# A change to a kernel

A Trainium2 kernel in raw Bass. Each change is traced through the code before it is run; then its result is given, and at the end why.

## The inputs

From the reference program:

~~~python
kernel_name = 'mk_gnn_resnorm_d4_gnn_r16_14e615'
~~~

The reference program's inputs, by name, type and shape:

~~~text
x: float32 [3125, 128]
src: int32 [53125]
dst: int32 [53125]
edge_attr_64: float32 [53125, 64]
edge_type_4: int32 [53125]
edge_weight: float32 [53125]
node_type_3: int32 [3125]
L0_gnn_W_R: float32 [4, 256, 128]
L0_gnn_b_R: float32 [4, 128]
L0_gnn_W_Q: float32 [4, 128, 128]
L0_gnn_b_Q: float32 [4, 128]
L0_gnn_W_K: float32 [4, 128, 128]
L0_gnn_b_K: float32 [4, 128]
L0_gnn_W_V: float32 [4, 128, 128]
L0_gnn_b_V: float32 [4, 128]
L0_gnn_a_w: float32 [256, 1]
L0_gnn_a_b: float32 [1]
L1_gnn_W1: float32 [320, 128]
L1_gnn_b1: float32 [128]
L1_gnn_W2: float32 [128, 128]
L1_gnn_b2: float32 [128]
L1_gnn_Wn: float32 [128, 128]
L1_gnn_bn: float32 [128]
L1_gnn_gamma: float32 [128]
L1_gnn_beta: float32 [128]
L2_gnn_global_context: float32 [64]
L2_gnn_Wk: float32 [3, 128, 128]
L2_gnn_Wq: float32 [3, 128, 128]
L2_gnn_Wv: float32 [3, 128, 128]
L2_gnn_rel_att: float32 [8, 16, 16]
L2_gnn_rel_msg: float32 [8, 16, 16]
L2_gnn_rel_pri: float32 [8]
L2_gnn_Wa: float32 [3, 128, 128]
L2_gnn_skip: float32 [3]
L2_gnn_ln_g: float32 [128]
L2_gnn_ln_b: float32 [128]
L2_gnn_film_w: float32 [64, 256]
L2_gnn_film_b: float32 [256]
~~~

## The kernel

This version passes the check below. Parts that the changes do not touch are left out, as marked.

~~~python
from contextlib import ExitStack
import concourse.bass as bass
from concourse import mybir
from concourse.alu_op_type import AluOpType as ALU
ACT = mybir.ActivationFunctionType
AX = mybir.AxisListType
F32 = mybir.dt.float32
I32 = mybir.dt.int32
P = 128
N = 3125
D = 128
E = 53125
J = 4
GE = J * P
Q = -(-E // GE)
T = Q * J
R = 4
H, DH = 8, 16
# ... lines 19 to 32 left out
GN = KN * P
NG = -(-N // GN)
CH = 13
NCH = Q // CH
RING = 2 * CH
NODES = NG * GN
REACH = 64
NEAR = 16
NEAR_KEYS = NEAR * R
TCOLS = NEAR + 2
# ... lines 43 to 49 stand in the diff
          L1_gnn_gamma, L1_gnn_beta, L2_gnn_global_context, L2_gnn_Wk, L2_gnn_Wq, L2_gnn_Wv,
          L2_gnn_rel_att, L2_gnn_rel_msg, L2_gnn_rel_pri, L2_gnn_Wa, L2_gnn_skip, L2_gnn_ln_g,
          L2_gnn_ln_b, L2_gnn_film_w, L2_gnn_film_b, out):
    top = ExitStack()
    def dram(name, shape, dt=F32):
        return nc.dram_tensor(name, shape, dt, kind="Internal").ap()
    x_pad = dram("x_padded", [NP, D])
    x_last = dram("x_last", [NODES + 4 * P, D])
# ... lines 58 to 62 left out
    msg_window = dram("msg_dst_table", [NODES + 4 * P, D])
    kv_table = dram("kv_table", [NG * GN, 2 * D])
    q_window = dram("q_table", [NODES + 4 * P, D])
    near_row = dram("group_offsets", [Q, GE])
# ... lines 67 to 73 stand in the diff
        return top.enter_context(nc.sbuf_tensor(name, shape, dt))
    ident = sb("ident", [P, P])
    iota = sb("iota", [P, R * P])
    ones = sb("ones", [P, P])
    rel_idx = sb("rel_idx", [P, T], I32)
    src_idx = sb("src_idx", [P, T], I32)
    tile_part_t = sb("tile_part_t", [P, T])
# ... lines 81 to 87 stand in the diff
    marks = sb("marks", [P, REACH + 2])
    tile_marks = sb("tile_marks", [P, TCOLS])
    x_sb = sb("x_sb", [P, NG, KN, D])
    def window_bases(engines, q):
# ... lines 92 to 94 left out
    def lay_out(src_t, w_t, near_t, part_t):
        with ExitStack() as ctx:
            def tmp(name, shape, dt=F32):
                return ctx.enter_context(nc.sbuf_tensor(name, shape, dt))
            def sem(name):
                return ctx.enter_context(nc.semaphore(name))
            src_i, dst_i, typ_i = (tmp(n, [Q, GE], I32) for n in ("src_i", "dst_i", "typ_i"))
            w_s, src_s, dst_s, typ_s, dl_s, key_s, idx_s = (tmp(n, [Q, GE]) for n in
# ... lines 103 to 109 stand in the diff
            edge_nodes, split, shift = tmp("edge_nodes", [Q, 2]), tmp("split", [Q, 4]), tmp("shift", [Q, 2])
            before, after = tmp("before", [P, P]), tmp("after", [P, P])
            ends = tmp("ends", [Q, 2, H])
            rows = tmp("rows", [H, 2, Q])
            zero_x = tmp("zero_x", [P, D])
# ... lines 115 to 124 stand in the diff
            last = E - (Q - 1) * GE
            with nc.Block() as block:
                @block.gpsimd
                def _(pool):
                    pool.memset(src_i[:, :], 0).then_inc(zeros_set, 1)
                    pool.memset(dst_i[:, :], N).then_inc(zeros_set, 1)
# ... lines 131 to 139 left out
                    pool.affine_select(out=ident[:, :], in_=ident[:, :], compare_op=ALU.not_equal, fill=1.0,
                                       base=0, pattern=[[-1, P]], channel_multiplier=1).then_inc(made, 1)
                    pool.affine_select(out=before[:, :], in_=before[:, :], compare_op=ALU.not_equal, fill=1.0,
                                       base=1, pattern=[[-1, P]], channel_multiplier=1).then_inc(made, 1)
                    pool.affine_select(out=after[:, :], in_=after[:, :], compare_op=ALU.not_equal, fill=1.0,
                                       base=-1, pattern=[[-1, P]], channel_multiplier=1).then_inc(made, 1)
# ... lines 146 to 159 left out
                def _(sp):
# ... lines 161 to 176 left out
                    sp.wait_ge(stored, 16)
                    sp.dma_start(base_sb[:, :], base_row.rearrange("(a t) -> a t", a=1)).then_inc(stored, 16)
                    sp.wait_ge(numbers, 3)
                    sp.dma_start(type_row, typ_s[:, :]).then_inc(stored, 16)
                    sp.wait_ge(keyed, 3)
                    sp.dma_start(key_row, key_s[:, :]).then_inc(stored, 16)
                    sp.wait_ge(near, 1)
# ... lines 184 to 190 stand in the diff
                def _(dve):
                    tiles = lambda a: a[:, :].rearrange("q (j e) -> q j e", e=P)
                    dve.wait_ge(edges_in, 16 * 12)
                    dve.tensor_copy(base_i[:, :], dst_i[:, ::P]).then_inc(based, 1)
                    dve.tensor_copy(dst_s[:, :], dst_i[:, :]).then_inc(numbers, 1)
# ... lines 196 to 201 stand in the diff
                    dve.tensor_copy(ends[:, 1, :], dst_s[:, GE - 1:GE].to_broadcast([Q, H])).then_inc(shifted, 1)
                    dve.tensor_scalar(near_s[:, :], dst_s[:, :], dst_s[:, 0:1], None, ALU.subtract).then_inc(near, 1)
                    dve.wait_ge(numbers, 3)
                    dve.scalar_tensor_tensor(out=idx_s[:, :], in0=src_s[:, :], scalar=float(R), in1=typ_s[:, :],
                                             op0=ALU.mult, op1=ALU.add).then_inc(keyed, 1)
                    dve.tensor_tensor(tiles(dl_s), tiles(dst_s), tiles(dst_s)[:, :, 0:1].to_broadcast([Q, J, P]),
                                      ALU.subtract).then_inc(keyed, 1)
                    dve.wait_ge(keyed, 2)
                    dve.scalar_tensor_tensor(out=key_s[:, :], in0=dl_s[:, :], scalar=float(R), in1=typ_s[:, :],
                                             op0=ALU.mult, op1=ALU.add).then_inc(keyed, 1)
# ... lines 212 to 217 stand in the diff
                    dve.tensor_scalar(shift[:, 1:2], near_s[:, GE - 1:GE], LAST, -1.0, ALU.subtract, ALU.mult).then_inc(near, 1)
                    dve.wait_ge(beside, 1)
# ... lines 220 to 243 left out
                    dve.tensor_copy(rows[:, :, :], ps_row).then_inc(joined, 1)
                    dve.memset(cont[:, :], 0.0).then_inc(joined, 1)
                    dve.memset(through[:, :], 0.0).then_inc(joined, 1)
                    dve.tensor_reduce(reach[:, :], ps_top, AX.X, ALU.max).then_inc(reached, 1)
                    dve.wait_ge(joined, 3)
                    dve.tensor_tensor(cont[:, 1:Q], rows[:, 0, 1:Q], rows[:, 1, 0:Q - 1], ALU.is_equal).then_inc(joined, 1)
                    dve.tensor_tensor(through[:, 1:Q + 1], rows[:, 0, :], rows[:, 1, :], ALU.is_equal).then_inc(joined, 1)
# ... lines 251 to 257 stand in the diff
                    dve.tensor_copy(wide[:, 0:2], reach[:, :]).then_inc(reached, 1)
                    dve.wait_ge(reached, 2 * NG + 1)
                    dve.tensor_copy(wide[:, 3:4], spread[:, :]).then_inc(reached, 1)
# ... lines 261 to 266 stand in the diff
                        dve.tensor_copy(to[:, :].rearrange("p (q j) -> p j q", j=J), ps[n][:, :, :]).then_inc(numbers, 1)
                    dve.wait_ge(numbers, 4)
                    dve.tensor_copy(src_idx[:, :], src_t[:, :]).then_inc(numbers, 1)
# ... lines 270 to 275 left out
                def _(pe):
                    def turn(n, frm):
                        for j in range(J):
                            mm = pe.transpose(ps[n][:, j, :], frm[:, j * P:(j + 1) * P], ident[0:Q, 0:Q])
                        mm.then_inc(turned, 1)
                    pe.wait_ge(made, 6)
                    pe.wait_ge(shifted, 1)
# ... lines 283 to 288 stand in the diff
                    turn(2, src_s)
                    turn(3, idx_s)
                    pe.wait_ge(shifted, 4)
                    pe.wait_ge(near, 6)
                    for n in range(2):
                        pe.transpose(ps_row[:, n, :], ends[:, n, :], ident[0:Q, 0:Q])
# ... lines 295 to 300 stand in the diff
                    turn(5, tile_part_s)
    def rows_of(table, g, width):
        flat = table.rearrange("(a k) f -> a (k f)", k=K4)
# ... lines 304 to 306 left out
    def scope(ctx, tag, slots=2):
        taken = []
        def sem(name):
            taken.append(nc.alloc_semaphore(f"{tag}_{name}"))
            return taken[-1]
# ... lines 312 to 315 left out
        return (lambda name, shape, dt=F32: ctx.enter_context(nc.sbuf_tensor(f"{tag}_{name}", shape, dt)),
                lambda name, shape: ctx.enter_context(nc.psum_tensor(f"{tag}_{name}", shape, F32)),
                sem,
                lambda name, n=slots: [sem(f"{name}{s}") for s in range(n)])
    def near_or_far(eng, program):
        reach = nc.values_load(wide[0:1, 1:2], engines=[eng.engine], min_val=0, max_val=GE - 1,
# ... lines 322 to 326 left out
    def as_spread(eng, program):
        reach = nc.values_load(wide[0:1, 3:4], engines=[eng.engine], min_val=0, max_val=GE,
# ... lines 329 to 333 left out
    def tiles_and_spread(eng, program):
        reach = nc.values_load(wide[0:1, 5:6], engines=[eng.engine], min_val=0, max_val=J * GE,
# ... lines 336 to 340 left out
    def by_bucket(eng, program):
        reach = nc.values_load(wide[0:1, 4:5], engines=[eng.engine], min_val=0, max_val=GE,
                               skip_runtime_bounds_check_because="every node has an edge of its own")
        with eng.If(reach < 2):
# ... lines 345 to 352 stand in the diff
        with eng.Else():
            program(GE // P, P, False)
    def group_base_of(engine, q):
        return nc.values_load(base_sb[0:1, bass.ds(q * J, 1)], engines=[engine], min_val=0, max_val=N,
                              skip_runtime_bounds_check_because="dst is a node")
    def hold(eng, semaphore, count):
        if not (isinstance(count, int) and count <= 0):
            eng.wait_ge(semaphore, count)
# ... lines 361 to 366 left out
        for table in tables:
            for a in range(NODES, table.shape[0], P):
                sp.dma_start(table[a:a + P, :], zeros[:, :]).then_inc(stored, 16)
    def rel_tables(u_cols, agg, share, parts, by_edge):
        with ExitStack() as ctx:
            tmp, psum, sem, pair = scope(ctx, "t0")
# ... lines 373 to 393 left out
            with nc.Block() as block:
                @block.sync
                def _(sp):
                    def load(g):
                        hold(sp, turned, g - 1)
                        sp.dma_start(xg[:, g % 2, :, :].rearrange("p k f -> p (k f)"), node_rows(x_pad, g)).then_inc(x_in[g % 2], 16)
# ... lines 400 to 521 left out
    def rel_layer(u_cols, agg, share, parts):
        with ExitStack() as ctx:
            tmp, psum, sem, pair = scope(ctx, "e0")
            GS, SLOTS, WS, KS, SS, AHEAD = 6, CH + 8, 3, 2, 2, CH + 8
            gathered = tmp("gathered", [P, GS, J, 2 * D])
            rel = tmp("rel", [P, SLOTS, J, D])
            keys, window = tmp("keys", [NEAR_KEYS, KS, GE]), tmp("window", [NEAR_KEYS, WS, J, D])
            spread = tmp("spread", [NEAR_KEYS, SS, GE])
# ... lines 530 to 533 left out
            pen_c = tmp("pen_c", [CROWS, GE + 1])
            ex, run, total = (tmp(n, [CROWS, GE]) for n in ("ex", "run", "total"))
# ... lines 536 to 549 left out
            h, y, rows = tmp("h", [P, KN, D]), tmp("y", [P, KN, D]), tmp("rows", [P, 2, KN, D])
# ... lines 551 to 565 left out
            links_in, cleared, set_up = sem("links_in"), sem("cleared"), sem("set_up")
# ... lines 567 to 572 left out
            JOIN, PARTS, N_WEIGHTS = 15, 13, 3 + J
# ... lines 574 to 617 left out
                def load(q):
                    bases = window_bases([sp.engine], q)
                    hold(sp, parted_keys, nw * (q - KS + 1))
                    sp.dma_start(keys[:, q % KS, :], key_row[q:q + 1, :].broadcast_to([NEAR_KEYS, GE])).then_inc(keys_in[q % KS], 16)
                    for w in range(nw):
                        at = nw * q + w
                        hold(sp, expanded, at - WS + 1)
                        for j in range(J):
                            sp.dma_start(window[:, at % WS, j, :], rel_window[bass.ds(bases[j] * R + w * NEAR_KEYS, NEAR_KEYS), :]).then_inc(win_in[at % WS], 16)
# ... lines 627 to 656 left out
                def expand(q):
                    for w in range(nw):
                        at = nw * q + w
                        pe.wait_ge(win_in[at % WS], 16 * J * (at // WS + 1))
                        pe.wait_ge(spread_made, at + 1)
                        if w == 0:
                            hold(pe, joined, q - 2)
                        for j in range(J):
                            mm = pe.matmul(ps_r[q % 3][:, j, :], spread[:, at % SS, j * P:(j + 1) * P], window[:, at % WS, j, :],
                                           start=(w == 0 and (nw == 1 or j == 0)), stop=(w == nw - 1), skip_group_check=True)
                        mm.then_inc(expanded, 1)
# ... lines 668 to 800 left out
                def spread_out(q, w):
                    at = nw * q + w
                    act.wait_ge(keys_in[q % KS], 16 * (q // KS + 1))
                    hold(act, spread_made, at)
                    hold(act, expanded, at - SS + 1)
                    act.activation(spread[:, at % SS, :], keys[:, q % KS, :], ACT.Abs, bias=key_lane[0:NEAR_KEYS, w:w + 1]).then_inc(parted_keys, 1)
                    act.wait_ge(parted_keys, at + 1)
                    act.activation(spread[:, at % SS, :], spread[:, at % SS, :], ACT.Relu, bias=1.0, scale=-1.0).then_inc(spread_made, 1)
# ... lines 809 to 1199 left out
    def messages(agg1, below, bucket):
        with ExitStack() as ctx:
            tmp, psum, sem, pair = scope(ctx, "e1")
            GS, WS, HS = 6, 4, 6
# ... lines 1204 to 1262 left out
                def load(q):
                    base = group_base_of(sp.engine, q)
                    hold(sp, sides_mm, nw * (q - HS + 1))
                    hold(sp, a_mm, nw * (q - HS + 1))
                    s = q % HS
                    if q < Q - 1:
                        sp.dma_start(mixed[:, s, :, REACH:REACH + REL], edge_attr_64[q * GE:(q + 1) * GE, :].rearrange("(j p) f -> p j f", p=P)).then_inc(attr_in[s], 16)
                    else:
                        sp.dma_start(mixed[0:rest, s, full, REACH:REACH + REL], edge_attr_64[E - rest:E, :]).then_inc(tail_in, 16)
                        sp.wait_ge(tail_in, 16)
                        sp.dma_start(mixed[:, s, 0:full, REACH:REACH + REL],
                                     edge_attr_64[q * GE:q * GE + full * P, :].rearrange("(j p) f -> p j f", p=P)).then_inc(attr_in[s], 16)
                    for w in range(nw):
                        at = nw * q + w
                        hold(sp, sides_mm, at - WS + 1)
                        sp.dma_start(lhs[0:REACH, at % WS, :], msg_window[bass.ds(base + w * REACH, REACH), :]).then_inc(win_in[at % WS], 16)
# ... lines 1279 to 1420 left out
            def act_program(act, nw, early):
# ... lines 1422 to 1487 left out
            def dve_program(dve, nw, early):
# ... lines 1489 to 1495 left out
                def bias(q):
# ... lines 1497 to 1499 left out
                def add(q):
                    base = group_base_of(dve.engine, q)
# ... lines 1502 to 1600 left out
            with nc.Block() as block:
# ... lines 1602 to 1614 left out
                def _(dve):
                    as_spread(dve, lambda nw, early: dve_program(dve, nw, early))
    def head_and_rows(agg2, parts, below, bucket, first_bucket, bucket_base):
# ... lines 1618 to 1624 stand in the diff
            SOFT_AT = [AT[c + 1] for c in range(PARTS)]
# ... lines 1626 to 1636 stand in the diff
                (("apart", H), ("mine_of", H), ("below_of", H), ("head_of", H), ("place_of", CH)))
            ends = tmp("ends", [H, 4, Q])
            onehot, weighted = tmp("onehot", [P, 2, J, REACH + 2]), tmp("weighted", [P, 2, J, D])
# ... lines 1640 to 1657 left out
            TU, RS, PIECE = 2 * J, 6, 4
# ... lines 1659 to 1672 left out
            ps_q = [psum(f"ps_q{s}", [P, J, D]) for s in range(2)]
# ... lines 1674 to 1679 left out
            ps_p = ps_j[0:Q, 0:2 * D].rearrange("q (n f) -> q n f", f=D)
            ps_w = ps_j[0:Q, 2 * D:2 * D + 2 * H].rearrange("q (n h) -> q n h", h=H)
# ... lines 1682 to 1688 stand in the diff
            SAID, BASES = 4, 4 * (Q // PIECE)
            links_in = sem("links_in")
            distant, spread_made, expanded, taken, reduced, weighed, marked, marked_far, summed, parted, added = (sem(n) for n in
                ("distant", "spread_made", "expanded", "taken", "reduced", "weighed", "marked", "marked_far", "summed", "parted", "added"))
            apart_made = sem("apart_made")
            rows_turned, soft, exped, back_turned, attn_ready, ends_laid, ends_mm, ends_out = (sem(n) for n in
                ("rows_turned", "soft", "exped", "back_turned", "attn_ready", "ends_laid", "ends_mm", "ends_out"))
            linked, step, j_exped, at_nodes, parts_turned, joint_mm, joined = (sem(n) for n in
                ("linked", "step", "j_exped", "at_nodes", "parts_turned", "joint_mm", "joined"))
            weights_in, pre, sig, film_mm, h_mm, kept, blended, stat, aggr, eps, rooted, flipped, shaped = (sem(n) for n in
# ... lines 1699 to 1705 stand in the diff
            total_at = []
            for p in range(Q):
# ... lines 1708 to 1723 left out
            def numbers(early):
                return {which: n for n, which in enumerate(x for t in range(first_row(early) + Q) for x in expansions(t, early))}
# ... lines 1726 to 1728 left out
            def count_of(t, early):
                s0 = first_row(early)
# ... lines 1731 to 1736 stand in the diff
                    eng.wait_ge(weighed, before + 1)
                else:
                    eng.wait_ge(sent[v % RING], 16 * J * len(range(Q + (v - Q) % RING, v, RING)))
            def softening(t, lag):
                return SOFT_AT.index(t - lag) if t - lag in SOFT_AT else None
            def pool_program(pool):
                for q in range(Q):
                    hold(pool, weighed, q - RING + 1)
                    hold(pool, expanded, q - 4)
                    pool.nop(nofuse=True)
# ... lines 1747 to 1753 stand in the diff
                    slot = (Q + q) % RING
                    pool.wait_ge(taken, number[True, q] + 1)
                    pool.wait_ge(expanded, number[True, min(q + 1, Q - 1)] + 1)
                    pool.wait_ge(tagged, q + 1)
                    pool.wait_ge(placed, q // 2 + 1)
                    pool.nop(nofuse=True)
                    for j in range(J):
                        pool.indirect_dma_start(in_order, bass.IndirectOffsetOnAxis(ap=row[:, q // 2 % RS, q % 2 * J + j:q % 2 * J + j + 1], axis=0),
                                                kv[:, slot, j, 0:D + 1], None).then_inc(sent[slot], 16)
                for slot in range(RING):
                    pool.wait_ge(sent[slot], 16 * J * len([q for q in range(Q) if (Q + q) % RING == slot]))
# ... lines 1765 to 1789 stand in the diff
                    for to, frm, n in ((ln_g, L2_gnn_ln_g, D), (ln_b, L2_gnn_ln_b, D), (film, L2_gnn_film_b, 2 * D)):
                        sp.dma_start(to, across(frm, n)).then_inc(weights_in, 16)
                    sp.dma_start(film_w, L2_gnn_film_w).then_inc(weights_in, 16)
                    sp.dma_start(context[:, :], L2_gnn_global_context.rearrange("(c a) -> c a", a=1)).then_inc(weights_in, 16)
                    sp.dma_start(types[:, :, :], type_pad[0:NG * GN].rearrange("(g p k) -> p g k", p=P, k=KN)).then_inc(weights_in, 16)
# ... lines 1795 to 1798 left out
                for t, ps, g, part in turns(early):
# ... lines 1800 to 1811 left out
                    for c in range(1, PARTS):
                        if t == AT[c] + min(SIZES[c] - 1, 9):
                            links(c)
                for t in sorted(late):
# ... lines 1816 to 1830 stand in the diff
                    s = u % 2
                    flat = lambda a: a.rearrange("p b t -> p (b t)")
# ... lines 1833 to 1867 left out
                def rows(c):
# ... lines 1869 to 1899 left out
                def join(g):
# ... lines 1901 to 1904 left out
                    for n in range(2):
                        pe.matmul(ps_n[n][:, 0:GN // 2], joint[0:W, :], at_node[0:W, n * (GN // 2):(n + 1) * (GN // 2)], start=True, stop=True).then_inc(joint_mm, 1)
                def products(g, a):
                    pe.wait_ge(joined, 2 * (g + 1))
                    for k in range(a, min(a + 2, KN)):
                        hold(pe, blended, NT * (KN * g + k - 1))
                        pe.matmul(ps_n[k % 2][:, 0:NT * D], of_nodes(agg2, g, k), wa[:, :, :].rearrange("f t c -> f (t c)"), start=True, stop=True).then_inc(h_mm, 1)
                blocks = 0
# ... lines 1913 to 1919 stand in the diff
                    if c is not None:
                        rows(c)
# ... lines 1922 to 1940 left out
                        join(g)
                    if part in (7, 9, 11):
# ... lines 1943 to 1957 stand in the diff
                        far = act.activation(onehot[:, p % 2, j, :], marks[:, :], ACT.Abs, bias=part_t[:, p * J + j:p * J + j + 1], scale=-1.0)
                    far.then_inc(apart_made, 1)
                    act.wait_ge(apart_made, p + 1)
                    act.activation(onehot[:, p % 2, :, :], onehot[:, p % 2, :, :], ACT.Relu, bias=1.0, scale=-1.0).then_inc(marked, 1)
# ... lines 1962 to 1980 left out
                def second_root(g):
                    act.wait_ge(eps2, g + 1)
# ... lines 1983 to 1989 stand in the diff
                    if part == 13:
                        first_root(g)
# ... lines 1992 to 1998 stand in the diff
                    else:
# ... lines 2000 to 2012 left out
            def dve_program(dve, nw, gw, early):
                number = numbers(early)
# ... lines 2015 to 2087 left out
                def add(p):
                    base = group_base_of(dve.engine, p)
                    for w in range(nw):
# ... lines 2091 to 2098 left out
                        if w == 0:
                            dve.tensor_copy(parts[:, :, :].rearrange("p q n -> p (q n)")[:, 2 * p + 1:2 * p + 3], ps_a[at % 2][:, gw:gw + 2]).then_inc(parted, 1)
                        dve.tensor_tensor(agg2[:, to], agg2[:, to], ps_a[at % 2][:, 0:gw], ALU.add).then_inc(added, 1)
# ... lines 2102 to 2108 stand in the diff
                    dve.wait_ge(soft, at + 1)
                    dve.tensor_tensor_scan(total[:, ::-1], pen_c[:, GE:0:-1], run[:, ::-1], -BIG, ALU.add, ALU.max).then_inc(soft, 1)
                    dve.wait_ge(soft, at + 2)
                    dve.tensor_tensor(ex[:, :], rows, total[:, :], ALU.subtract).then_inc(soft, 1)
                    hold(dve, ends_laid, c)
                    dve.tensor_copy(row_ends[:, 0:2], total[:, 0:GE:GE - 1]).then_inc(soft, 1)
# ... lines 2115 to 2129 stand in the diff
                                      place_of[:, :].unsqueeze(1).to_broadcast([ROWS, 4, CH]), ALU.mult).then_inc(ends_laid, 1)
                def take_ends(c):
                    dve.wait_ge(ends_mm, c + 1)
                    dve.tensor_copy(ends[:, :, AT[c]:AT[c + 1]], ps_e[:, :, 0:SIZES[c]]).then_inc(ends_out, 1)
# ... lines 2134 to 2351 left out
            with nc.Block() as block:
                @block.gpsimd
                def _(pool):
# ... lines 2355 to 2370 stand in the diff
            RS, HS, AS, SIDE, FORE = 6, 8, 4, 2 * BUCKET, 4
            PER = 4
            rows = tmp("rows", [P, RS, PER, J, D + 1])
# ... lines 2374 to 2376 left out
            bias, y, z = (tmp(n, [P, 2, KN, D]) for n in ("bias", "y", "z"))
# ... lines 2378 to 2382 left out
            cleared, moved, shifted, marked, distant, marked_a, summed, added, n_mm, own_made, mixed, stat, aggr, eps, rooted, flipped, normed = (sem(n) for n in
                ("cleared", "moved", "shifted", "marked", "distant", "marked_a", "summed", "added", "n_mm", "own_made", "mixed", "stat", "aggr", "eps", "rooted",
                 "flipped", "normed"))
            stored = pair("stored")
# ... lines 2387 to 2399 left out
            def sync_program(sp, nw, early):
                def load(c):
                    hold(sp, summed, nw * PER * (c - RS + 1))
                    sp.dma_start(rows[:, c % RS, :, :, :].rearrange("p g j f -> p g (j f)"),
                                 in_order[c * PER * GE:(c + 1) * PER * GE, :].rearrange("(g p j) f -> p g (j f)", p=P, j=J)).then_inc(rows_in[c % RS], 16)
                def store(g):
                    sp.wait_ge(normed, g + 1)
                    for a, b in ((0, P),) if g < NG - 1 else ((0, left // 16 * 16), (left // 16 * 16, left)):
                        sp.dma_start(out[g * GN + a * KN:g * GN + b * KN, :].rearrange("(a k) f -> a (k f)", k=KN),
                                     z[a:b, g % 2, :, :].rearrange("p k f -> p (k f)")).then_inc(stored[g % 2], 16)
                late = {}
                for t, g, part in turns(early):
                    if part == 3:
                        late[t + RS * PER] = g
                    if t in late:
                        store(late.pop(t))
                    if t % PER == 0 and t < Q:
                        load(t // PER)
                for t in sorted(late):
                    store(late[t])
                sp.wait_ge(stored[0], 16 * (-(-NG // 2) + 1))
                sp.wait_ge(stored[1], 16 * (NG // 2))
            def pe_program(pe, nw, early):
                def total_up(q):
                    for w in range(nw):
                        at = nw * q + w
                        by_v, by_s = marks_of(q, nw)
                        if by_scalar(q, nw):
                            pe.wait_ge(marked_a, by_s + 1)
                        else:
                            pe.wait_ge(marked, by_v + w + 1)
                        hold(pe, added, at - AS + 1)
                        for j in range(J):
                            mm = pe.matmul(ps_a[at % AS][:, :], rows[:, q // PER % RS, q % PER, j, 0:D], onehot[:, at % HS, j, :], start=(j == 0), stop=(j == J - 1))
                        mm.then_inc(summed, 1)
                def update(g):
                    pe.wait_ge(added, nw * (min(READY[g], Q - 1) + 1))
                    hold(pe, mixed, g - 1)
                    for k in range(KN):
                        mm = pe.matmul(ps_n[g % 2][:, k, :], of_nodes(sums, g, k), ident[:, :], start=True, stop=True)
                    mm.then_inc(n_mm, 1)
                for t, g, part in turns(early):
                    if t < Q:
                        total_up(t)
                    if part == 0:
                        update(g)
            def act_program(act, nw, early):
# ... lines 2447 to 2471 left out
            def dve_program(dve, nw, early):
# ... lines 2473 to 2517 left out
                for t, g, part in turns(early):
                    if nw > 1 and t < Q:
                        if t % PER == 0:
                            shift(t // PER)
                        base = base_of(t)
# ... lines 2523 to 2591 left out
~~~

## The check

Each version is built for the chip and then run in the instruction-level simulator with its race detector on. The run must end, and the outputs must be finite and agree with the reference within bounds. A version can fail by a data race, a semaphore race, a deadlock, NaN or inf, wrong values, a read of memory that it has not written, or a refusal by the build. The simulator fills memory that was never written with NaN and refuses most reads of bytes that still belong to an earlier tile.

## Change 1, to the kernel above

~~~diff
--- before.py
+++ after.py
@@ -43,7 +43,8 @@
 CROWS = CH * R
 FIRST, LAST = 1000.0, 2000.0
 READY = [E // N * GN * (g + 1) // GE + 1 for g in range(NG - 1)] + [Q - 1]
-SAFE = [E // N * GN * (g + 1) // GE - 3 for g in range(NG - 1)] + [Q - 1]
+QUAD = 4
+SAFE = [(GN * (g + 1) - P) * (E // N) // (QUAD * GE) for g in range(NG - 1)] + [Q // QUAD - 1]
 def build(nc, x, src, dst, edge_attr_64, edge_type_4, edge_weight, node_type_3,
           L0_gnn_W_R, L0_gnn_b_R, L0_gnn_W_Q, L0_gnn_b_Q, L0_gnn_W_K, L0_gnn_b_K, L0_gnn_W_V, L0_gnn_b_V,
           L0_gnn_a_w, L0_gnn_a_b, L1_gnn_W1, L1_gnn_b1, L1_gnn_W2, L1_gnn_b2, L1_gnn_Wn, L1_gnn_bn,
@@ -67,7 +68,7 @@
     key_row = dram("tile_keys", [Q, GE])
     type_row = dram("edge_types", [Q, GE])
     pen_row = dram("segment_gates", [Q, GE + 1])
-    same_row = dram("segment_links", [Q, GE + 1])
+    quad_row = dram("quad_offsets", [Q, GE])
     by_edge_rows = [dram(f"by_edge_{n}", [P, T]) for n in range(4)]
     in_order = dram("rows_by_src", [Q * GE, D + 1])
     def sb(name, shape, dt=F32):
@@ -81,7 +82,7 @@
     base_sb = sb("base_sb", [1, T], I32)
     cont = sb("cont", [H, Q + 1])
     through = sb("through", [H, Q + 2])
-    wide = sb("wide", [1, 6], I32)
+    wide = sb("wide", [1, 7], I32)
     lane = sb("lane", [P, P // WIN])
     key_lane = sb("minus_key_lane", [P, P // NEAR])
     first_s = sb("first_s", [Q, 1])
@@ -103,7 +104,9 @@
                                                              ("w_s", "src_s", "dst_s", "typ_s", "dl_s", "key_s", "idx_s"))
             pen, same = tmp("pen", [Q, GE + 1]), tmp("same", [Q, GE + 1])
             in_first, in_last = tmp("in_first", [Q, GE]), tmp("in_last", [Q, GE])
-            near_s, part_s, flag_s, tile_part_s = (tmp(n, [Q, GE]) for n in ("near_s", "part_s", "flag_s", "tile_part_s"))
+            near_s, part_s, flag_s, tile_part_s, quad_s = (tmp(n, [Q, GE]) for n in ("near_s", "part_s", "flag_s", "tile_part_s", "quad_s"))
+            quad_of, quad_first, quad_top = tmp("quad_of", [Q, Q]), tmp("quad_first", [Q, 1]), tmp("quad_top", [Q, 1])
+            quad_far = tmp("quad_far", [1, 1])
             base_i = tmp("base_i", [Q, J], I32)
             top_s, far_s, reach = tmp("top_s", [Q, 1]), tmp("far_s", [Q, 1]), tmp("reach", [1, 2])
             late, spread = tmp("late", [1, 2 * NG - 1]), tmp("spread", [1, 1])
@@ -115,10 +118,11 @@
             zero_i = tmp("zero_i", [NP - N, 1], I32) if NP - N <= P else tmp("zero_i", [1, NP - N], I32)
             zeros_set, edges_in, pads_in, made, shifted, based, numbers, keyed, linked, near, turned, copied, stored = (sem(n) for n in
                 ("zeros_set", "edges_in", "pads_in", "made", "shifted", "based", "numbers", "keyed", "linked", "near", "turned", "copied", "stored"))
-            beside, tops_turned, joined, reached = (sem(n) for n in ("beside", "tops_turned", "joined", "reached"))
+            beside, tops_turned, joined, reached, quads_told, quads_mm = (sem(n) for n in ("beside", "tops_turned", "joined", "reached", "quads_told", "quads_mm"))
             N_TAB = 6
             ps = [ctx.enter_context(nc.psum_tensor(f"lay_ps{i}", [P, J, Q], F32)) for i in range(N_TAB)]
             ps_small = ctx.enter_context(nc.psum_tensor("lay_small", [P, 512], F32))
+            ps_quad = ctx.enter_context(nc.psum_tensor("lay_quad", [P, 512], F32))
             ps_row = ps_small[0:H, 0:2 * Q].rearrange("h (n q) -> h n q", q=Q)
             ps_top = ps_small[0:1, 2 * Q:4 * Q].rearrange("a (n q) -> a n q", q=Q)
             ps_beside = ps_small[0:Q, 4 * Q:4 * Q + 2]
@@ -184,7 +188,8 @@
                     sp.dma_start(near_row, near_s[:, :]).then_inc(stored, 16)
                     sp.wait_ge(linked, 5)
                     sp.dma_start(pen_row, pen[:, :]).then_inc(stored, 16)
-                    sp.dma_start(same_row, same[:, :]).then_inc(stored, 16)
+                    sp.wait_ge(quads_told, 3)
+                    sp.dma_start(quad_row, quad_s[:, :]).then_inc(stored, 16)
                     sp.wait_ge(stored, 16 * 7)
                     sp.wait_ge(pads_in, 16 * n_pads)
                 @block.vector
@@ -196,6 +201,9 @@
                     dve.tensor_copy(src_s[:, :], src_i[:, :]).then_inc(numbers, 1)
                     dve.tensor_copy(typ_s[:, :], typ_i[:, :]).then_inc(numbers, 1)
                     dve.wait_ge(numbers, 1)
+                    dve.wait_ge(made, 6)
+                    dve.tensor_copy(quad_of[:, :].rearrange("k (b r) -> k b r", r=QUAD),
+                                    ident[0:Q, 0:Q:QUAD].unsqueeze(2).to_broadcast([Q, Q // QUAD, QUAD])).then_inc(quads_told, 1)
                     dve.tensor_scalar(edge_nodes[:, :], dst_s[:, 0:GE:GE - 1], 1.0, None, ALU.add).then_inc(shifted, 1)
                     dve.tensor_copy(first_s[:, :], dst_s[:, 0:1]).then_inc(shifted, 1)
                     dve.tensor_copy(ends[:, 0, :], dst_s[:, 0:1].to_broadcast([Q, H])).then_inc(shifted, 1)
@@ -212,6 +220,12 @@
                     dve.tensor_reduce(top_s[:, :], dl_s[:, :], AX.X, ALU.max).then_inc(keyed, 1)
                     dve.wait_ge(near, 1)
                     dve.tensor_reduce(far_s[:, :], near_s[:, :], AX.X, ALU.max).then_inc(keyed, 1)
+                    dve.wait_ge(quads_mm, 1)
+                    dve.tensor_copy(quad_first[:, :], ps_quad[0:Q, 0:1]).then_inc(quads_told, 1)
+                    dve.wait_ge(quads_told, 2)
+                    dve.tensor_scalar(quad_s[:, :], dst_s[:, :], quad_first[:, 0:1], None, ALU.subtract).then_inc(quads_told, 1)
+                    dve.wait_ge(quads_told, 3)
+                    dve.tensor_reduce(quad_top[:, :], quad_s[:, :], AX.X, ALU.max).then_inc(quads_told, 1)
                     dve.tensor_scalar(in_first[:, :], dst_s[:, :], dst_s[:, 0:1], None, ALU.is_equal).then_inc(near, 1)
                     dve.tensor_scalar(in_last[:, :], dst_s[:, :], dst_s[:, GE - 1:GE], None, ALU.is_equal).then_inc(near, 1)
                     dve.tensor_scalar(split[:, 2:3], near_s[:, GE - 1:GE], 0.0, None, ALU.is_gt).then_inc(near, 1)
@@ -251,7 +265,7 @@
                     dve.wait_ge(reached, 1)
                     for g in range(NG - 1):
                         dve.tensor_scalar(late[:, g:g + 1], rows[0:1, 0, READY[g] + 1:READY[g] + 2], float(GN * (g + 1)), float(GE), ALU.is_lt, ALU.mult).then_inc(reached, 1)
-                        dve.tensor_scalar(late[:, NG + g:NG + g + 1], rows[0:1, 0, SAFE[g]:SAFE[g] + 1], float(GN * (g + 1) - REACH), float(GE), ALU.is_gt, ALU.mult).then_inc(reached, 1)
+                        dve.tensor_scalar(late[:, NG + g:NG + g + 1], rows[0:1, 0, QUAD * SAFE[g]:QUAD * SAFE[g] + 1], float(GN * (g + 1) - P), float(GE), ALU.is_gt, ALU.mult).then_inc(reached, 1)
                     dve.tensor_copy(late[:, NG - 1:NG], reach[:, 1:2]).then_inc(reached, 1)
                     dve.wait_ge(reached, 2 * NG)
                     dve.tensor_reduce(spread[:, :], late[:, :], AX.X, ALU.max).then_inc(reached, 1)
@@ -261,6 +275,11 @@
                     dve.scalar_tensor_tensor(out=wide[:, 2:3], in0=reach[:, 0:1], scalar=float(REACH // NEAR), in1=reach[:, 1:2],
                                              op0=ALU.mult, op1=ALU.max).then_inc(reached, 1)
                     dve.scalar_tensor_tensor(out=wide[:, 5:6], in0=reach[:, 0:1], scalar=float(REACH // NEAR), in1=spread[:, :],
+                                             op0=ALU.mult, op1=ALU.max).then_inc(reached, 1)
+                    dve.wait_ge(quads_mm, 2)
+                    dve.tensor_reduce(quad_far[:, :], ps_quad[0:1, Q:2 * Q], AX.X, ALU.max).then_inc(reached, 1)
+                    dve.wait_ge(reached, 2 * NG + 6)
+                    dve.scalar_tensor_tensor(out=wide[:, 6:7], in0=quad_far[:, :], scalar=float(REACH) / P, in1=spread[:, :],
                                              op0=ALU.mult, op1=ALU.max).then_inc(reached, 1)
                     for n, to in ((2, src_t), (3, rel_idx), (5, tile_part_t)):
                         dve.wait_ge(turned, n + 1)
@@ -283,6 +302,9 @@
                     pe.matmul(ps_beside[:, 0:1], before[0:Q, 0:Q], edge_nodes[:, 1:2], start=True, stop=True)
                     pe.matmul(ps_beside[:, 1:2], after[0:Q, 0:Q], edge_nodes[:, 0:1], start=True, stop=True).then_inc(beside, 1)
                     turn(0, w_s)
+                    pe.wait_ge(quads_told, 1)
+                    pe.wait_ge(shifted, 2)
+                    pe.matmul(ps_quad[0:Q, 0:1], quad_of[:, :], first_s[:, :], start=True, stop=True).then_inc(quads_mm, 1)
                     pe.wait_ge(near, 1)
                     turn(1, near_s)
                     pe.wait_ge(keyed, 2)
@@ -295,6 +317,8 @@
                     pe.wait_ge(keyed, 5)
                     pe.transpose(ps_top[:, 0, :], top_s[:, :], ident[0:Q, 0:Q])
                     pe.transpose(ps_top[:, 1, :], far_s[:, :], ident[0:Q, 0:Q]).then_inc(tops_turned, 1)
+                    pe.wait_ge(quads_told, 4)
+                    pe.transpose(ps_quad[0:1, Q:2 * Q], quad_top[:, :], ident[0:Q, 0:Q]).then_inc(quads_mm, 1)
                     pe.wait_ge(near, 13)
                     turn(4, part_s)
                     pe.wait_ge(linked, 3)
@@ -345,8 +369,8 @@
             program(1, True)
         with eng.Else():
             program(GE // (2 * BUCKET) + 1, False)
-    def far_spread(eng, program):
-        reach = nc.values_load(wide[0:1, 3:4], engines=[eng.engine], min_val=0, max_val=GE,
+    def quads_or_far(eng, program):
+        reach = nc.values_load(wide[0:1, 6:7], engines=[eng.engine], min_val=0, max_val=GE,
                                skip_runtime_bounds_check_because="every node has an edge of its own")
         with eng.If(reach < REACH):
             program(1, REACH, True)
@@ -1618,7 +1642,7 @@
         with ExitStack() as ctx:
             tmp, psum, sem, pair = scope(ctx, "e2")
             ROWS = CH * H
-            RING, WS = 24, 3
+            RING, WS, OS = 24, 3, 2
             SIZES = [CH] * NCH
             PARTS = len(SIZES)
             AT = [sum(SIZES[:c]) for c in range(PARTS + 1)]
@@ -1626,11 +1650,11 @@
             NODE_STEPS = 17
             chunk_of = [(c, i) for c in range(PARTS) for i in range(SIZES[c])]
             kv = tmp("kv", [P, RING, J, 2 * D])
-            offsets, window = tmp("offsets", [P, WS, GE]), tmp("window", [P, WS, D])
+            offsets, window = tmp("offsets", [P, OS, 2, GE]), tmp("window", [P, WS, D])
             spread = tmp("spread", [P, 2, GE])
             minus_lane = tmp("minus_lane", [P, P // WIN])
             a_now, attn = tmp("a_now", [P, 2, J, ROWS]), tmp("attn", [P, 2, CH, J * H])
-            pen_c, same_c = tmp("pen_c", [ROWS, GE + 1]), tmp("same_c", [ROWS, GE + 1])
+            pen_c = tmp("pen_c", [ROWS, GE + 1])
             ex, run, total = (tmp(n, [ROWS, GE]) for n in ("ex", "run", "total"))
             row_ends, laid = tmp("row_ends", [ROWS, 4]), tmp("laid", [ROWS, 4, CH])
             apart, mine_of, below_of, head_of, place_of = (tmp(n, [ROWS, s]) for n, s in
@@ -1682,7 +1706,7 @@
             ps_e = ps_j[0:H, 384:384 + 4 * CH].rearrange("h (n i) -> h n i", i=CH)
             ps_n = [psum(f"ps_n{s}", [P, 512]) for s in range(2)]
             cleared, set_up = sem("cleared"), sem("set_up")
-            win_in, offsets_in, src_in, sent = pair("win_in", WS), pair("offsets_in", WS), pair("src_in", RING), pair("sent", RING)
+            win_in, offsets_in, src_in, sent = pair("win_in", WS), pair("offsets_in", OS), pair("src_in", RING), pair("sent", RING)
             own_stored = pair("own_stored", NG)
             prepared, bucketed, scanned, carried, counted, chosen, ranked, placed, tagged, starts_mm, starts_out, based = (sem(n) for n in
                 ("prepared", "bucketed", "scanned", "carried", "counted", "chosen", "ranked", "placed", "tagged", "starts_mm", "starts_out", "based"))
@@ -1699,7 +1723,7 @@
                 ("weights_in", "pre", "sig", "film_mm", "h_mm", "kept", "blended", "stat", "aggr", "eps", "rooted", "flipped", "shaped"))
             own_made, again, stat2, aggr2, eps2, rooted2, flipped2, normed2, pads_stored = (sem(n) for n in
                 ("own_made", "again", "stat2", "aggr2", "eps2", "rooted2", "flipped2", "normed2", "pads_stored"))
-            SOFT, JOIN, N_WEIGHTS, SET_UP = 9, 16, 8, 4
+            SOFT, JOIN, N_WEIGHTS, SET_UP = 10, 16, 8, 4
             n_pre = 1 + NT + NT + 2 + NT
             wide_b = lambda a: a[:, :].unsqueeze(1).to_broadcast([P, KN, D])
             flat = lambda a: a.rearrange("h q n -> h (q n)")
@@ -1731,6 +1755,8 @@
                 if early:
                     return counts.get(t)
                 return (t - s0) // 2 if t >= s0 and (t - s0) % 2 == 0 and (t - s0) // 2 < Q // 2 else None
+            def last_of(b, of, early):
+                return 1 + numbers(early)[b >= Q // of, b % (Q // of) * of + of - 1]
             def slot_free(eng, v):
                 before = v - RING
                 if before < Q:
@@ -1747,7 +1773,7 @@
                     for j in range(J):
                         pool.indirect_dma_start(kv[:, q % RING, j, :], None, kv_table,
                                                 bass.IndirectOffsetOnAxis(ap=src_idx[:, q * J + j:q * J + j + 1], axis=0)).then_inc(src_in[q % RING], 16)
-                far_spread(pool, lambda nw, gw, early: send_rows(pool, early))
+                quads_or_far(pool, lambda nw, gw, early: send_rows(pool, early))
             def send_rows(pool, early):
                 number = numbers(early)
                 for q in range(Q):
@@ -1765,25 +1791,41 @@
             def sync_program(sp, nw, gw, early):
                 def links(c):
                     hold(sp, soft, SOFT * c)
-                    for to, frm in ((pen_c, pen_row), (same_c, same_row)):
-                        for h in range(H):
-                            sp.dma_start(to[h * CH:h * CH + SIZES[c], :], frm[AT[c]:AT[c + 1], :]).then_inc(links_in, 16)
+                    for h in range(H):
+                        sp.dma_start(pen_c[h * CH:h * CH + SIZES[c], :], pen_row[AT[c]:AT[c + 1], :]).then_inc(links_in, 16)
                 number = numbers(early)
-                def load(rows, q):
-                    n = number[rows, q]
-                    base = group_base_of(sp.engine, q)
-                    hold(sp, spread_made, nw * (n - WS + 1))
-                    sp.dma_start(offsets[0:gw, n % WS, :], near_row[q:q + 1, :].broadcast_to([gw, GE])).then_inc(offsets_in[n % WS], 16)
+                def rows_there(rows, q):
                     if rows:
                         if q == 0:
                             sp.wait_ge(pads_stored, 16 * 4)
                         for g in range(NG):
-                            if q == (SAFE[g - 1] + 1 if early and g else 0):
+                            if q == (QUAD * (SAFE[g - 1] + 1) if early and g else 0):
                                 sp.wait_ge(own_stored[g], 16)
+                def load(rows, q):
+                    table = x_last if rows else q_window
+                    if nw == 1:
+                        if q % 2 == 0:
+                            b = (rows * Q + q) // 2
+                            if b >= OS:
+                                sp.wait_ge(spread_made, last_of(b - OS, 2, early))
+                            sp.dma_start(offsets[:, b % OS, :, :], quad_row[q:q + 2, :].rearrange("(a g) e -> a g e", a=1).broadcast_to([P, 2, GE])).then_inc(offsets_in[b % OS], 16)
+                        if q % QUAD == 0:
+                            b = (rows * Q + q) // QUAD
+                            base = group_base_of(sp.engine, q)
+                            rows_there(rows, q)
+                            if b >= WS:
+                                sp.wait_ge(expanded, last_of(b - WS, QUAD, early))
+                            sp.dma_start(window[:, b % WS, :], table[bass.ds(base, P), :]).then_inc(win_in[b % WS], 16)
+                        return
+                    n = number[rows, q]
+                    base = group_base_of(sp.engine, q)
+                    hold(sp, spread_made, nw * (n - OS + 1))
+                    sp.dma_start(offsets[:, n % OS, 0, :], near_row[q:q + 1, :].broadcast_to([P, GE])).then_inc(offsets_in[n % OS], 16)
+                    rows_there(rows, q)
                     for w in range(nw):
                         at = nw * n + w
                         hold(sp, expanded, at - WS + 1)
-                        sp.dma_start(window[0:gw, at % WS, :], (x_last if rows else q_window)[bass.ds(base + w * gw, gw), :]).then_inc(win_in[at % WS], 16)
+                        sp.dma_start(window[:, at % WS, :], table[bass.ds(base + w * P, P), :]).then_inc(win_in[at % WS], 16)
                 def weights():
                     sp.dma_start(skip[:, :], across(L2_gnn_skip, NT)).then_inc(weights_in, 16)
                     sp.dma_start(wa[:, :, :], L2_gnn_Wa.rearrange("t f c -> f t c")).then_inc(weights_in, 16)
@@ -1816,15 +1858,17 @@
                     store(late[t])
             def pe_program(pe, nw, gw, early):
                 number = numbers(early)
-                def expand(n):
+                def expand(rows, q):
+                    n = number[rows, q]
                     for w in range(nw):
                         at = nw * n + w
-                        pe.wait_ge(win_in[at % WS], 16 * (at // WS + 1))
+                        slot = (rows * Q + q) // QUAD if nw == 1 else at
+                        pe.wait_ge(win_in[slot % WS], 16 * (slot // WS + 1))
                         pe.wait_ge(spread_made, at + 1)
                         if w == 0:
                             hold(pe, taken, n - 1)
                         for j in range(J):
-                            mm = pe.matmul(ps_q[n % 2][:, j, :], spread[0:gw, at % 2, j * P:(j + 1) * P], window[0:gw, at % WS, :],
+                            mm = pe.matmul(ps_q[n % 2][:, j, :], spread[:, at % 2, j * P:(j + 1) * P], window[:, slot % WS, :],
                                            start=(w == 0 and (nw == 1 or j == 0)), stop=(w == nw - 1), skip_group_check=True)
                         mm.then_inc(expanded, 1)
                 def count(u):
@@ -1913,7 +1957,7 @@
                 chunks = 0
                 for t, ps, g, part in turns(early):
                     for which in expansions(t, early):
-                        expand(number[which])
+                        expand(*which)
                     for p in ps:
                         total_up(p)
                     c = softening(t, 0)
@@ -1943,15 +1987,17 @@
                         products(g, part - 7)
             def act_program(act, nw, gw, early):
                 number = numbers(early)
-                def spread_out(n):
+                def spread_out(rows, q):
+                    n = number[rows, q]
+                    slot = (rows * Q + q) // 2 if nw == 1 else n
                     act.wait_ge(set_up, SET_UP)
-                    act.wait_ge(offsets_in[n % WS], 16 * (n // WS + 1))
+                    act.wait_ge(offsets_in[slot % OS], 16 * (slot // OS + 1))
                     for w in range(nw):
                         at = nw * n + w
                         hold(act, expanded, at - 1)
-                        act.activation(spread[0:gw, at % 2, :], offsets[0:gw, n % WS, :], ACT.Abs, bias=minus_lane[0:gw, w:w + 1]).then_inc(distant, 1)
+                        act.activation(spread[:, at % 2, :], offsets[:, slot % OS, q % 2 if nw == 1 else 0, :], ACT.Abs, bias=minus_lane[:, w:w + 1]).then_inc(distant, 1)
                         act.wait_ge(distant, at + 1)
-                        act.activation(spread[0:gw, at % 2, :], spread[0:gw, at % 2, :], ACT.Relu, bias=1.0, scale=-1.0).then_inc(spread_made, 1)
+                        act.activation(spread[:, at % 2, :], spread[:, at % 2, :], ACT.Relu, bias=1.0, scale=-1.0).then_inc(spread_made, 1)
                 def mark(p):
                     hold(act, summed, nw * (p - 1))
                     for j in range(J):
@@ -1983,7 +2029,7 @@
                     hold(act, flipped2, g)
                     act.activation(root2[:, :], var_eps2[:, :], ACT.Sqrt).then_inc(rooted2, 1)
                 if nw == 1:
-                    spread_out(0)
+                    spread_out(False, 0)
                 for t, ps, g, part in turns(early):
                     if part == 1:
                         join_exponents(g)
@@ -1992,7 +2038,7 @@
                     if part == 15:
                         second_root(g)
                     for which in expansions(t + 1 if nw == 1 else t, early):
-                        spread_out(number[which])
+                        spread_out(*which)
                     if nw == 1:
                         if t + 1 in totals:
                             mark(totals[t + 1])
@@ -2102,7 +2148,7 @@
                 def maxima(c):
                     at = SOFT * c
                     dve.wait_ge(rows_turned, c + 1)
-                    dve.wait_ge(links_in, 32 * H * (c + 1))
+                    dve.wait_ge(links_in, 16 * H * (c + 1))
                     hold(dve, back_turned, c)
                     rows = ps_s[:, :, :].rearrange("r j e -> r (j e)")
                     dve.tensor_tensor_scan(run[:, :], pen_c[:, 0:GE], rows, -BIG, ALU.add, ALU.max).then_inc(soft, 1)
@@ -2115,15 +2161,17 @@
                 def sums(c):
                     at = SOFT * c
                     dve.wait_ge(exped, c + 1)
-                    dve.tensor_tensor_scan(run[:, :], same_c[:, 0:GE], ex[:, :], 0.0, ALU.mult, ALU.add).then_inc(soft, 1)
+                    dve.tensor_scalar(total[:, :], pen_c[:, 0:GE], 0.0, None, ALU.is_ge).then_inc(soft, 1)
                     dve.wait_ge(soft, at + 5)
+                    dve.tensor_tensor_scan(run[:, :], total[:, :], ex[:, :], 0.0, ALU.mult, ALU.add).then_inc(soft, 1)
+                    dve.wait_ge(soft, at + 6)
                     dve.tensor_tensor_scan(total[:, ::-1], pen_c[:, GE:0:-1], run[:, ::-1], -BIG, ALU.add, ALU.max).then_inc(soft, 1)
-                    dve.wait_ge(soft, at + 6)
+                    dve.wait_ge(soft, at + 7)
                     dve.tensor_copy(row_ends[:, 2:4], total[:, 0:GE:GE - 1]).then_inc(soft, 1)
                 def shares(c):
                     at = SOFT * c
                     dve.reciprocal(run[:, :], total[:, :]).then_inc(soft, 1)
-                    dve.wait_ge(soft, at + 8)
+                    dve.wait_ge(soft, at + 9)
                     dve.tensor_tensor(ex[:, :], ex[:, :], run[:, :], ALU.mult).then_inc(soft, 1)
                     hold(dve, ends_mm, c)
                     dve.tensor_tensor(laid[:, :, :], row_ends[:, :].unsqueeze(2).to_broadcast([ROWS, 4, CH]),
@@ -2355,16 +2403,16 @@
                     pool_program(pool)
                 @block.sync
                 def _(sp):
-                    far_spread(sp, lambda nw, gw, early: sync_program(sp, nw, gw, early))
+                    quads_or_far(sp, lambda nw, gw, early: sync_program(sp, nw, gw, early))
                 @block.tensor
                 def _(pe):
-                    far_spread(pe, lambda nw, gw, early: pe_program(pe, nw, gw, early))
+                    quads_or_far(pe, lambda nw, gw, early: pe_program(pe, nw, gw, early))
                 @block.scalar
                 def _(act):
-                    far_spread(act, lambda nw, gw, early: act_program(act, nw, gw, early))
+                    quads_or_far(act, lambda nw, gw, early: act_program(act, nw, gw, early))
                 @block.vector
                 def _(dve):
-                    far_spread(dve, lambda nw, gw, early: dve_program(dve, nw, gw, early))
+                    quads_or_far(dve, lambda nw, gw, early: dve_program(dve, nw, gw, early))
     def last_nodes(first_bucket, bucket_base):
         with ExitStack() as ctx:
             tmp, psum, sem, pair = scope(ctx, "n3")
~~~

### Trace

1. Hunks in order.
- `SAFE` changes unit, from groups to quads of four groups.
- DRAM `same_row` becomes `quad_row`. `wide` grows to [1,7].
- lay_out adds `quad_s`, `quad_of`, `quad_first`, `quad_top`, `quad_far`, semaphores `quads_told` and `quads_mm`, and PSUM `ps_quad`.
- SP stores `quad_s` in place of `same`. DVE and PE gain the quad chain.
- `late` reads `rows` at `QUAD * SAFE[g]`. `wide[:, 6:7]` is written.
- `far_spread` becomes `quads_or_far`.
- head_and_rows: `offsets` becomes [P,2,2,GE], `same_c` goes, `SOFT` becomes 10, and `last_of` is added.
- `load`, `expand` and `spread_out` go by quad (window) and pair (offsets).
- `links_in` counts halve. `sums` forms its gate by `is_ge` into `total`.

2. Sizes. E=53125 and GE=512 give Q=104, which is 26 quads and 52 pairs, all whole. `quad_of` viewed "k b r" is [104,26,4]; `ident[0:Q, 0:Q:4]` is [104,26], broadcast by 4. Column m is therefore one-hot at row 4*(m//4). The matmul with `first_s` gives the first dst of each quad: group 7 gets group 4's value. The result is correct.

3. Is every source of the quad chain made first?
- `quad_of` follows `dve.wait_ge(made, 6)`, the count PE already awaits before using `ident`, and makes quads_told 1.
- PE waits quads_told 1 and shifted 2. On DVE, shifted 1 is `edge_nodes` and 2 is `first_s`.
- The matmul gives quads_mm 1, and DVE copies `quad_first` (told 2). The wait for 2 precedes `quad_s` (3), and the wait for 3 precedes `quad_top` (4).
- PE waits told 4 and transposes (quads_mm 2). DVE waits 2 before reading PSUM.

Each read-after-write has its semaphore, which the Trainium skill's Vector page requires even on one engine.

4. Can this cycle? DVE's wait on quads_mm 1 needs PE past the `beside` matmuls and `turn(0, w_s)`. Those need made 6 and shifted 1, both before DVE's wait. PE's next wait, near 1, also precedes it on DVE. PE's wait for told 4 comes after keyed 5, and DVE reaches told 4 needing only quads_mm 1. Pool's lines 131 to 139 are left out, but PE already needed made 6 before DVE could pass `beside`. No cycle is shown.

5. PSUM. The six `ps` tensors are 4*104*4 = 1664 bytes, under one bank each. With `ps_small` and `ps_quad` that makes eight of eight banks. In `ps_quad` the PE write of columns Q to 2Q comes after told 4, which follows DVE's read of column 0. The two engines never meet in that bank. Width 2Q=208 fits 512.

6. Count of `reached`: 1 for reach, 2(NG-1) for the loop, 1 for the `late` copy, making 2NG. Then spread 1, wide 0:2, wide 3:4, wide 2:3 and wide 5:6 reach 2NG+5, and `quad_far` makes 2NG+6. The wait is 2NG+6, so it agrees. `stored` still totals seven: base_row, base_sb, type, key, near, pen, quad.

7. Gate. `wide[6]` = max(quad_far*0.5, spread) and the test is below 64. A quad reach of 127 gives 63.5, so either rounding is safe; 128 gives 64 and goes to the far program. Spread below 64 still protects the 64-wide scatter. With about 17 edges per node a quad of 2048 edges spans about 121 nodes, so the near program is expected.

8. Window loads, nw=1. Quad b = (rows*104+q)//4 uses slot b%3 and count 16*(b//3+1).
- q=0 gives b=0, slot 0, 16. q=12 gives b=3, slot 0, 32, after `expanded >= last_of(0)` = 4, so groups 0 to 3 have been multiplied.
- Row quad 0 is b=26, slot 2, waiting on `last_of(23)`, the last of groups 92 to 95.
- The last is b=51, slot 0, 288.
- `expand` computes the same slot and count.

9. Offsets. Pair b uses slot b%2. At q=4, b=2 waits spread_made ≥ last_of(0)=2. Relu's increment follows Abs's read of `offsets`, so the overwrite is ordered. The old lead demanded n-2 for n=4, also 2, so at q=4 the near program's offset wait is no tighter. The window wait is n-8, looser than the old n-2. The AP [1,2,512] broadcast to [P,2,512] matches the destination.

10. Does `last_of` need all q expansions numbered before row ones? `numbers` rests on `first_row` and `expansions`, left out. If the first row expansion preceded group 101, SP would await a later event. The printed `hold(pool, expanded, q - 4)` and the kv slots `(Q + q) % RING` both treat rows as following the queries. No printed line contradicts that.

11. Early row reads. The window is 128 rows from the quad base. `late` rejects a base above GN*(g+1)-P at quad SAFE[g], so through that quad the rows end inside group g. The next quad is `QUAD * (SAFE[g - 1] + 1)` in `rows_there`, which waits own_stored[g]. That index is a multiple of 4, so the nw=1 branch, which calls `rows_there` only then, never skips it. Trial GN=640: waits fall at q=20, 40, 60, 84 against the former 19, 40, 61, 83. One is a step earlier; the store's place on SP is in left-out lines, and no cycle follows from the printed ones.

12. Unwritten rows? Quad 25 starts at edge 51200, node about 3011, so it reads to about 3139. The old last group started near 3102 and read to 3166. The new end is lower. In `spread[:, ...]` all 128 partitions are written by Abs, whose bias `minus_lane[:, w]` was already used at full height in the far program.

13. Far program, nw=4: offsets slot n%2 waits `nw*(n-1)`, covering expansion n-2. Windows keep `at % WS`. Memory: offsets grow 2048 bytes and `same_c` frees 2052.

14. `SOFT`: scan 1, total 2, ex 3, ends 4, is_ge 5, run 6, total 7, ends 8, reciprocal 9, ex 10. Waits at+5, +6, +7, +9 match their producers. `laid` reads `row_ends` after +9. `links_in` is H DMAs of 16 per chunk, matching `16 * H * (c + 1)`. Waits on `soft` by PE and ACT lie in left-out lines; a form in `SOFT` follows the constant.

15. The new write of `total` by `is_ge`: step 4 on DVE reads `total[:, 0:GE:GE - 1]`, and no wait for at+4 is printed before step 5. ACT's `exped` need not cover step 4. Is that a race? It is write-after-read on one strict FIFO; the Trainium skill says the next Vector op starts after the pipe empties, and its stale cases are read-after-write. The earlier full write of `total` is at step 2, waited at+2. It closes on hardware order, though a stricter detector could object.

16. Gate values: `pen_c` is added before a max with -BIG as the seed, so zero means linked and negative means cut. `is_ge` 0 gives the 1/0 gate of `same`. The lines forming `pen` are left out.

17. Weighing. No certain fault was met. The riskiest new access is the early 128-row read of `x_last`, closed by `sp.wait_ge(own_stored[g], 16)` with the `late` test. The residue is step 15 as a possible race and steps 10 and 11 as possible deadlocks. The forecast is a pass.

Verdict before the run: it passes the check (chance of passing: 70 in 100).

### Result

The version failed with a data race.

~~~text
RaceCondition: Single-core race (core 0)
WRITE(e2_total) without proper synchronization with prior op READ(e2_total) which is DVE instruction #3368, but this WRITE is only synchronized with DVE instructions through #3367.
Prior Instruction I-206544 : DVE TensorCopy wait:S[e2_ends_laid]>=7 out=[dt.float32@e2_row_ends_set:[[4, 104], [1, 2]]] in=[dt.float32@e2_total_set:[[512, 104], [511, 2]]]  update:S[e2_soft]++1
Current Instruction I-206563 : DVE TensorScalarPtr wait:S[e2_exped]>=8 out=[dt.float32@e2_total_set:[[512, 104], [1, 512]]] in=[dt.float32@e2_pen_c_set:[[513, 104], [1, 512]], 0] op0=AluOpType.is_ge reverse0=False op1=AluOpType.bypass reverse1=False apply_transpose=False is_tensor_scalar_addr=False is_scalar_tensor_tensor=False is_tensor_tensor_scan=False negate_second_output=False  update:S[e2_soft]++1
~~~

## Trying a fix

Step 15 found this: the READ of `e2_total` is the ends copy into `row_ends[:, 0:2]`, `e2_ends_laid` >= 7, so c = 7; the WRITE is the `is_ge`, `e2_exped` >= 8. DVE #3368 is uncovered, coverage reaches #3367. `sums` must await `soft` at + 4.

~~~diff
--- before.py
+++ after.py
@@ -2162,4 +2162,5 @@
                     at = SOFT * c
                     dve.wait_ge(exped, c + 1)
+                    dve.wait_ge(soft, at + 4)
                     dve.tensor_scalar(total[:, :], pen_c[:, 0:GE], 0.0, None, ALU.is_ge).then_inc(soft, 1)
                     dve.wait_ge(soft, at + 5)
~~~

The ends copy is the fourth increment of `soft` in a chunk, so the wait orders its read of `total` before the overwrite. It stands earlier in the same queue and needs nothing from `sums`, so no cycle arises, and no count changes. The later waits at + 5, + 6, + 7 and + 9 still match. The risk left is a second fault in left-out waits on `soft` or in the quad loads. Chance of passing: 87 in 100.

The patched version passed the check.

The run confirms that one wait closes the reported race and that no second fault stops the check; the patched version was not run on a chip. The wait cures the fault with a true order on the copy's increment. It keeps the whole change. The quad hunks passed together with it; no run tested one of them alone.

## Why change 1 failed

The rule comes from the message: the checker wants synchronization for a write after a read between two compute instructions of the Vector engine too. The wait on `exped` gives none over the last instruction of `maxima`.

Before the change `sums` began with a scan into `run`, and `total` was first rewritten after `dve.wait_ge(soft, at + 5)`. That value needed all four increments of `maxima`, so the wait covered the copy.

On a chip it is likely only the checker that objects: the Trainium skill's PSUM page says the Vector queue is strict FIFO, and the stale cases measured on its Vector page are read-after-write. No chip run shows this pair.

The trace in hindsight. Step 15 found the exact pair and the missing wait, then closed it with "It closes on hardware order, though a stricter detector could object." That was the false step. The check includes a race detector, and the printed code treats one engine's order as insufficient: `dve.wait_ge(soft, at + 5)` and its neighbours stand between successive DVE instructions. Asking what had guarded the copy before would have led to the old scan's fifth increment and the wait on it; the change moved the first write of `total` ahead of that wait. Step 15 also took the drain as a rule, though the Vector page says an op that is not held starts earlier.

Step 14 checked "+5, +6, +7, +9" against their producers but not whether + 4 was awaited before the new write.

Step 17 listed possible deadlocks at steps 10 and 11. The patched version has those lines unchanged and passed the check, so they were no fault there.

To carry over. When a change reuses a buffer as scratch, find its earlier readers, those on the writing engine included, and the wait or explicit drain that covers each read before the new write; in this check, engine order alone does not count for write-after-read on the Vector engine.
